# A change to a kernel

A Trainium2 kernel in raw Bass. Each change is traced through the code before it is run; then its result is given, and at the end why.

## The inputs

From the reference program:

~~~python
kernel_name = 'mk_adj_resnorm_d4_adj_r2_2fde83'
~~~

The reference program's inputs, by name, type and shape:

~~~text
x: float32 [16, 512, 128]
adj: float32 [512, 512]
L0_gnn_weight: float32 [128, 128]
L0_gnn_bias: float32 [128]
L1_gnn_w3_w: float32 [128, 256]
L1_gnn_w3_b: float32 [128]
L1_gnn_u3_w: float32 [128, 128]
L1_gnn_u3_b: float32 [128]
L1_gnn_w4_w: float32 [128, 256]
L1_gnn_w4_b: float32 [128]
L1_gnn_w5_w: float32 [128, 256]
L1_gnn_w5_b: float32 [128]
L1_gnn_u5_w: float32 [128, 128]
L1_gnn_u5_b: float32 [128]
L2_gnn_W: float32 [128, 128]
L2_gnn_b: float32 [128]
L3_gnn_W: float32 [2, 128, 128]
L3_gnn_e: float32 [1, 128]
L3_gnn_bias: float32 [128]
~~~

## The kernel

This version passes the check below. Parts that the changes do not touch are left out, as marked.

~~~python
from contextlib import ExitStack
import concourse.bass as bass
from concourse import mybir
P = 128
B, N, D = 16, 512, 128
T = N // P
STEPS = 5
EPS_NORM, EPS_LN = 1e-12, 1e-5
NEG = -9000000000000000.0
LOWEST = -3.0e38
COUNT_CAP = 200.0
F32 = mybir.dt.float32
F32R = mybir.dt.float32r
BF16 = mybir.dt.bfloat16
I32 = mybir.dt.int32
ALU = mybir.AluOpType
ACT = mybir.ActivationFunctionType
L0, L2, L3 = 0, STEPS + 1, STEPS + 2
UNITS = B * (STEPS + 3)
LAST = B * STEPS
AFTER = B * (STEPS + 1)
LOOP_FROM = 2 * B
LOOPS = STEPS - 2
STATE_LAG = 4
# ... lines 25 to 31 stand in the diff
    return B <= u < AFTER
# ... lines 33 to 39 stand in the diff
    return [u for u in NORMED if u + turn_lag(u) + LAGS[what][stage(u) != L0] == s]
def shared(n):
    return stage(n) == L0 or n == UNITS - 1 or len(norms_at(n + turn_lag(n) + LAGS["norm"][1], "norm")) == 2
SHARED = [u for u in NORMED if shared(u)]
# ... lines 44 to 49 left out
D_ROW_AT = B + 3
SUM_AT = 3
LATE_AT = 4
EXP_AT = VALUE_AT + 1
# ... lines 54 to 60 stand in the diff
def turns_at(s):
    found = []
    if is_inner(s - STATE_LAG):
        found.append(("state", s - STATE_LAG))
# ... lines 65 to 68 left out
    found += [("back", u) for u in norms_at(s, "split") if stage(u) in (L0, L2)]
    if s == BEFORE_AT:
        found.append(("before", 0))
# ... lines 72 to 85 left out
TURNS = [x for s in range(SLOTS) for x in turns_at(s)]
TURN_NO = {x: i for i, x in enumerate(TURNS)}
def read_by_act(turn):
    return turn[0] == "back" and stage(turn[1]) == L0
def reads(k):
    return sum(read_by_act(x) == read_by_act(TURNS[k]) for x in TURNS[:k + 1])
def nth(order, u):
    return order.index(u) + 1
def y_count(u):
    return u + 1 if u < B else u - B * STEPS + 1
def flat(v):
    return v.rearrange("p a n -> p (a n)")
def graph_layers(nc, x, adj, w0, b0, w3, b3, u3, ub3, w4, b4, w5, b5, u5, ub5, w2, b2, wl3, e, bl3, mix_dram, out):
    with ExitStack() as ctx:
        def sb(name, shape, dt=F32):
            return ctx.enter_context(nc.sbuf_tensor(name, shape, dt))
        def sem(name):
            return ctx.enter_context(nc.semaphore(name))
        def bank(name):
            return ctx.enter_context(nc.psum_tensor(name, [P, N], F32))
        res = sb("res", [P, B, T, D])
        nat_hi = sb("nat_hi", [P, B, T, D], F32R)
        nat_lo = sb("nat_lo", [P, B, T, D], F32R)
        feat = sb("feat", [P, B, N])
        adj_hi = sb("adj_hi", [P, T, N], F32R)
        adj_lo = sb("adj_lo", [P, T, N], F32R)
        eye_hi = sb("eye_hi", [P, T, N], F32R)
        eye_lo = sb("eye_lo", [P, T, N], F32R)
        later = sb("later", [P, T, N])
        with nc.sbuf_tensor("rows", [P, T, N], F32) as rows:
            pass
        with ExitStack() as again:
            def part(name, dt):
# ... lines 119 to 139 stand in the diff
        length = sb("length", [P, 4, T])
        stats = sb("stats", [P, 4, T, 6])
        mean_var = sb("mean_var", [P, RING, T, 2])
        rstd = sb("rstd", [P, RING, T])
        shift = sb("shift", [P, RING, T])
        e_last = sb("e_last", [P, 1])
        e_col = sb("e_col", [P, 1])
        row_sum, row_d, row_max, exp_sum, exp_inv, diag = (sb(n, [P, T]) for n in
                                                          ("row_sum", "row_d", "row_max", "exp_sum", "exp_inv", "diag"))
        before, upto, kcol = (sb(n, [P, 1]) for n in ("before", "upto", "kcol"))
        kcol_int = sb("kcol_int", [P, 1], I32)
        def as_bf16(a, b):
            return flat(feat[:, a:b, :]).bitcast(BF16)
        count = as_bf16(4, 6)
        mask = as_bf16(6, 8)
        late = mask
        chosen = feat[:, 8:12, :]
        mix = feat[:, 12:16, :]
        diag_d = feat[:, 10, :]
        d_row = feat[:, 11, :]
        kk_int = feat[:, 0, 0:P].bitcast(I32)
        kk = feat[:, 0, P:2 * P]
        owner = feat[:, 1, 0:P]
# ... lines 163 to 187 stand in the diff
        mask_made, neg_made, counted, owner_made = sem("mask_made"), sem("neg_made"), sem("counted"), sem("owner_made")
        owner_t_made, late_added = sem("owner_t_made"), sem("late_added")
        max_made, exp_made, mix_made = sem("max_made"), sem("exp_made"), sem("mix_made")
        count_made, diag_apart, diag_in, diag_m_made = sem("count_made"), sem("diag_apart"), sem("diag_in"), sem("diag_m_made")
        mix_stored, mix_loaded = sem("mix_stored"), sem("mix_loaded")
        x_hi_made, x_lo_first, x_lo_rest = sem("x_hi_made"), sem("x_lo_first"), sem("x_lo_rest")
        agg_done, agg_hi_made, agg_lo_made = sem("agg_done"), sem("agg_hi_made"), sem("agg_lo_made")
# ... lines 195 to 205 stand in the diff
        statted, aggregated = sem("statted"), sem("aggregated")
# ... lines 207 to 214 stand in the diff
                eng.wait_ge(normed, nth(SHARED, u))
            eng.wait_ge(normed_act, nth(NORMED, u))
        def run(eng, slot):
            for s in range(LOOP_FROM):
# ... lines 219 to 222 left out
            for s in range(LOOP_FROM + LOOPS * B, SLOTS):
                slot(s, lambda v: v)
        block = ctx.enter_context(nc.Block())
        @block.sync
# ... lines 227 to 240 stand in the diff
                sp.dma_start(raw[:, at:at + 2 * D], src).then_inc(param_in, 16)
            sp.dma_start(raw[:, RAW_U3:RAW_U3 + D], u3).then_inc(param_in, 16)
# ... lines 243 to 251 stand in the diff
            sp.dma_start(e_last[:, :], e[0:1, P - 1:P].to_broadcast([P, 1])).then_inc(param_in, 16)
            for b in range(5, B):
                load_x(b)
            sp.wait_ge(mix_made, T)
            sp.dma_start(mix_dram.rearrange("(p t) m -> p t m", t=T), mix).then_inc(mix_stored, 16)
            sp.wait_ge(mix_stored, 16)
            sp.wait_ge(l2_lo_made, T)
            sp.dma_start(later[:, :, :], mix_dram.rearrange("(p t) m -> p t m", t=T)).then_inc(mix_loaded, 16)
            sp.dma_start(diag[:, :], mix_dram.rearrange("n m -> (n m)")[0:N * N:N + 1]
                         .rearrange("(p t) -> p t", t=T), allow_slow_non_contiguous=True).then_inc(diag_in, 16)
            for u in range(UNITS - B, UNITS):
# ... lines 263 to 269 stand in the diff
            act.activation(nat_hi[:, 0, :, :], res[:, 0, :, :], ACT.Copy).then_inc(x_hi_made, 1)
# ... lines 271 to 279 stand in the diff
            def norm(n, first, end):
                i = NORMED.index(n)
                act.wait_ge(rstd_made, i + 1)
                act.wait_ge(shift_made, i + 1)
                for t in range(first, end):
                    last = act.activation(res[:, n % B, t, :], res[:, n % B, t, :], ACT.Identity,
                                          scale=rstd[:, i % RING, t:t + 1], bias=shift[:, i % RING, t:t + 1])
                if end == T:
                    last.then_inc(normed_act, 1)
            def slot(s, ahead):
                u = s - 2
                if is_step(u):
                    act.wait_ge(z_done, ahead(u - B + 1))
                    if u >= B + 2:
                        act.wait_ge(move_made, ahead(u - B - 1))
                    act.activation(gate_z[:, u % 2, :], gate_ps[u % 2][:, :], ACT.Sigmoid,
                                   bias=bias[:, B_Z:B_Z + 1]).then_inc(z_made, 1)
# ... lines 297 to 300 left out
                for n in norms_at(s, "back"):
                    if stage(n) == L0:
                        k = TURN_NO["back", n]
                        act.wait_ge(turned, k + 1)
                        if n in (4, 6, 8, 10, 12):
                            act.wait_ge(turned, TURN_NO["chosen", T - 1] + 1)
                        if n == 6:
                            act.wait_ge(late_added, T)
                        if n == 8:
                            act.wait_ge(turned, TURN_NO["value", T - 1] + 1)
# ... lines 311 to 314 left out
                        act.activation(feat[:, n, :], turn_ps[k % 2][:, :], ACT.Copy).then_inc(turn_read_act, 1)
                for n in norms_at(s, "norm"):
                    if stage(n) == L0:
                        norm(n, T // 2, T)
                if s < UNITS:
# ... lines 320 to 326 stand in the diff
                    if u >= B + 2:
                        act.wait_ge(state_made, ahead(u - B - 1))
                    act.activation(cand[:, u % 2, :], cand_ps[u % 2][:, :], ACT.Tanh,
                                   bias=bias[:, B_H:B_H + 1]).then_inc(cand_made, 1)
                for n in norms_at(s, "norm"):
# ... lines 332 to 350 stand in the diff
                    if s > B:
                        act.wait_ge(gate_done, ahead(s))
                    act.wait_ge(turn_read_act, min(s - B + 1, B) if s < 2 * B else B)
# ... lines 354 to 365 stand in the diff
                    if u > B:
                        act.wait_ge(cand_done, ahead(u - B))
                    act.activation(reset_hi[:, :], gate_r[:, u % 2, :], ACT.Copy).then_inc(reset_hi_made, 1)
                u = s - STATE_LAG
                if is_inner(u):
                    k = TURN_NO["state", u]
                    act.wait_ge(turned, ahead(k + 1))
                    act.wait_ge(agg_done, ahead(u + 1))
                    act.activation(nat_hi[:, u % B, :, :], turn_ps[k % 2][:, :].rearrange("p (t d) -> p t d", t=T),
                                   ACT.Copy).then_inc(state_hi_made, 1)
                for n in norms_at(s, "norm"):
                    if stage(n) != L0:
# ... lines 378 to 388 stand in the diff
                    act.activation(nat_hi[:, s + 3, :, :], res[:, s + 3, :, :], ACT.Copy).then_inc(x_hi_made, 1)
                k = s - ADJ_AT
                if 0 <= k < T:
                    n = TURN_NO["adj", k]
                    act.wait_ge(turned, n + 1)
                    act.activation(adj_hi[:, k, :], turn_ps[n % 2][:, :], ACT.Copy).then_inc(adj_hi_made, 1)
                k = s - SUM_AT
                if 0 <= k < T:
# ... lines 397 to 399 left out
                    act.activation(feat[:, 3, :], rows[:, k, :], ACT.Copy, accum_out=row_sum[:, k:k + 1]).then_inc(row_sum_made, 1)
                if s == 1:
                    act.wait_ge(mask_made, T)
                    act.wait_ge(const_made, consts)
                    act.activation(flat(mix), mask, ACT.Identity, scale=-NEG, bias=neg[:, 0:1]).then_inc(neg_made, 1)
                k = s - WEIGHTS_AT
# ... lines 406 to 413 stand in the diff
                if 0 <= k < T:
                    act.wait_ge(max_made, k + 1)
                    act.activation(mix[:, k, :], mix[:, k, :], ACT.Exp, bias=row_max[:, k:k + 1],
                                   accum_out=exp_sum[:, k:k + 1]).then_inc(exp_made, 1)
# ... lines 418 to 420 left out
                if 0 <= k < T:
                    act.wait_ge(agg_done, B)
                    act.wait_ge(l2_made, k + 1)
                    act.activation(eye_hi[:, k, :], later[:, k, :], ACT.Copy,
                                   scale=row_d[:, k:k + 1]).then_inc(l2_hi_made, 1)
                k = s - MIX_AT
                if 0 <= k < T:
                    n = TURN_NO["mix", k]
                    act.wait_ge(turned, n + 1)
# ... lines 430 to 433 left out
        def _(pool):
            steps = [0]
            def link(ins):
                steps[0] += 1
                ins.then_inc(chain_pool, 1)
                pool.wait_ge(chain_pool, steps[0])
# ... lines 440 to 456 left out
            def slot(s, ahead):
# ... lines 458 to 500 left out
                if s == LAST:
                    pool.wait_ge(mix_loaded, 16)
                    pool.affine_select(later[:, :, :], later[:, :, :], pattern=[[-1, T], [1, N]],
# ... lines 504 to 507 left out
        def _(dve):
            steps = [0]
            def link(ins):
                steps[0] += 1
                ins.then_inc(chain_dve, 1)
                dve.wait_ge(chain_dve, steps[0])
            def x_lo(b):
# ... lines 515 to 520 stand in the diff
            x_lo(0)
            for k in range(T):
# ... lines 523 to 531 stand in the diff
                    dve.wait_ge(turned, TURN_NO[key] + 1)
                    return turn_ps[TURN_NO[key] % 2]
                for n in norms_at(s, "back"):
                    if stage(n) == L2:
                        if n == AFTER:
                            dve.wait_ge(turn_read, reads(TURN_NO["diagonal", 0]))
                        dve.tensor_tensor(feat[:, n % B, :], turn_of("back", n)[:, :], diag_row[:, :],
                                          ALU.mult).then_inc(turn_read, 1)
                if s == BEFORE_AT + 1:
                    link(dve.tensor_copy(kk, kk_int))
                    link(dve.tensor_copy(kcol[:, :], kcol_int[:, :]))
                    dve.tensor_copy(before[:, :], turn_of("before", 0)[:, 0:1]).then_inc(turn_read, 1)
                    dve.wait_ge(turn_read, reads(TURN_NO["before", 0]))
                    link(dve.tensor_tensor(upto[:, :], before[:, :], count[:, T * N - 1:T * N], ALU.add))
                    link(dve.tensor_scalar(owner, kk, before[:, 0:1], None, ALU.is_gt))
                    link(dve.scalar_tensor_tensor(out=owner, in0=kk, scalar=upto[:, 0:1], in1=owner,
                                                  op0=ALU.is_le, op1=ALU.mult))
                    dve.tensor_copy(owner_b, owner).then_inc(owner_made, 1)
                    dve.tensor_scalar(count, count, before[:, 0:1], None, ALU.add).then_inc(count_made, 1)
                    dve.wait_ge(count_made, 1)
                    dve.tensor_tensor(count, count, mask, ALU.mult).then_inc(count_made, 1)
                if s == OWNER_AT + 1:
                    dve.tensor_copy(owner_t, turn_of("owner", 0)[:, 0:P]).then_inc(turn_read, 1)
                    dve.wait_ge(neg_made, 1)
                    dve.wait_ge(count_made, 2)
                    dve.tensor_scalar(late, count, float(P), None, ALU.is_gt).then_inc(owner_t_made, 1)
# ... lines 558 to 565 stand in the diff
                k = s - CHOSEN_AT - 1
                if 0 <= k < T:
                    dve.tensor_scalar(chosen[:, k, :], turn_of("chosen", k)[:, :], kcol[:, 0:1], e_col[:, 0:1],
                                      ALU.is_equal, ALU.mult).then_inc(turn_read, 1)
                k = s - VALUE_AT - 1
                if 0 <= k < T:
                    dve.wait_ge(late_added, k + 1)
                    dve.tensor_tensor_reduce(out=mix[:, k, :], in0=mix[:, k, :], in1=turn_of("value", k)[:, :],
                                             scale=1.0, scalar=LOWEST, op0=ALU.add, op1=ALU.max,
                                             accum_out=row_max[:, k:k + 1]).then_inc(turn_read, 1)
                    dve.wait_ge(turn_read, reads(TURN_NO["value", k]))
                    dve.tensor_scalar(row_max[:, k:k + 1], row_max[:, k:k + 1], -1.0, None, ALU.mult).then_inc(max_made, 1)
                if s == D_ROW_AT + 1:
                    dve.tensor_copy(d_row, turn_of("d_row", 0)[:, :]).then_inc(turn_read, 1)
                    dve.wait_ge(turn_read, reads(TURN_NO["d_row", 0]))
                if s == DIAGONAL_AT + 1:
                    dve.tensor_copy(diag_row[:, :], turn_of("diagonal", 0)[:, :]).then_inc(turn_read, 1)
                for n in norms_at(s, "add"):
                    i, b = NORMED.index(n), n % B
                    if stage(n) == L0:
# ... lines 586 to 592 stand in the diff
                        if is_step(n):
                            k = TURN_NO["result", n]
# ... lines 595 to 602 stand in the diff
                    if shared(n):
                        i = NORMED.index(n)
                        dve.wait_ge(rstd_made, i + 1)
                        for t in range(T // 2):
                            last = dve.tensor_scalar(res[:, n % B, t, :], res[:, n % B, t, :],
# ... lines 608 to 614 stand in the diff
                u = s - 2
                if is_step(u):
                    dve.wait_ge(cand_made, ahead(u - B + 1))
                    dve.tensor_tensor(cand[:, u % 2, :], cand[:, u % 2, :], feat[:, u % B, :],
                                      ALU.subtract).then_inc(diff_made, 1)
                    dve.wait_ge(diff_made, ahead(u - B + 1))
                    dve.wait_ge(z_made, ahead(u - B + 1))
                    dve.tensor_tensor(cand[:, u % 2, :], cand[:, u % 2, :], gate_z[:, u % 2, :],
                                      ALU.mult).then_inc(move_made, 1)
                u = s - 1
                if is_step(u):
                    dve.wait_ge(r_made, ahead(u - B + 1))
                    dve.tensor_tensor(gate_r[:, u % 2, :], gate_r[:, u % 2, :], feat[:, u % B, :],
                                      ALU.mult).then_inc(reset_made, 1)
                if is_step(s):
# ... lines 630 to 639 stand in the diff
                    dve.tensor_tensor(reset_lo[:, :], gate_r[:, u % 2, :], reset_hi[:, :].bitcast(F32),
                                      ALU.subtract).then_inc(reset_lo_made, 1)
                u = s - STATE_LAG
                if is_inner(u):
                    dve.wait_ge(state_hi_made, ahead(u - B + 1))
                    dve.tensor_tensor(nat_lo[:, u % B, :, :],
                                      turn_ps[TURN_NO["state", u] % 2][:, :].rearrange("p (t d) -> p t d", t=T),
                                      nat_hi[:, u % B, :, :].bitcast(F32), ALU.subtract).then_inc(turn_read, 1)
                for n in norms_at(s, "stats"):
                    i, b = NORMED.index(n), n % B
                    if is_step(n):
                        dve.wait_ge(turn_read, reads(TURN_NO["result", n]))
                    else:
                        dve.wait_ge(rows_read, y_count(n))
                    for t in range(T):
                        last = dve.bn_stats(stats[:, i % 4, t, :], res[:, b, t, :])
                    last.then_inc(statted, 1)
                    dve.wait_ge(statted, i + 1)
                    for t in range(T):
                        last = dve.bn_aggr(mean_var[:, i % RING, t, :], stats[:, i % 4, t, :])
                    last.then_inc(aggregated, 1)
# ... lines 661 to 670 stand in the diff
                    dve.scalar_tensor_tensor(out=shift[:, i % RING, :], in0=mean_var[:, i % RING, :, 0], scalar=-1.0,
                                             in1=rstd[:, i % RING, :], op0=ALU.mult, op1=ALU.mult).then_inc(shift_made, 1)
                k = s - ADJ_AT
                if 0 <= k < T:
                    dve.wait_ge(adj_hi_made, k + 1)
                    dve.tensor_tensor(adj_lo[:, k, :], turn_ps[TURN_NO["adj", k] % 2][:, :],
                                      adj_hi[:, k, :].bitcast(F32), ALU.subtract).then_inc(turn_read, 1)
                k = s - MIX_AT
                if 0 <= k < T:
                    dve.wait_ge(mix_hi_made, k + 1)
                    dve.tensor_tensor(adj_lo[:, k, :], turn_ps[TURN_NO["mix", k] % 2][:, :],
                                      adj_hi[:, k, :].bitcast(F32), ALU.subtract).then_inc(turn_read, 1)
# ... lines 683 to 692 left out
                if s == D_ROW_AT - 1:
                    dve.wait_ge(row_d_made, 1)
                    dve.wait_ge(turned, TURN_NO["value", T - 1] + 1)
                    for t in range(T):
                        last = dve.tensor_scalar(diag_d[:, t * P:(t + 1) * P], ident[:, :], row_d[:, t:t + 1], None, ALU.mult)
# ... lines 698 to 709 left out
                if s == DIAGONAL_AT - 1:
# ... lines 711 to 713 left out
                    for t in range(T):
                        last = dve.tensor_scalar(diag_m[:, t * P:(t + 1) * P], ident[:, :], diag[:, t:t + 1], None, ALU.mult)
# ... lines 716 to 718 left out
        def _(pe):
            pe.wait_ge(ident_made, 1)
            def turn_rows(to, m, k):
                for t in range(T):
                    last = pe.transpose(to[:, t * P:(t + 1) * P], m[:, t, k:k + T * (P - 1) + 1:T], ident[:, :])
                return last
            for t in range(T):
                pe.wait_ge(adj_in[t], 16)
                for k in range(T):
                    block = prep_ps[k][:, t * P:(t + 1) * P]
                    last = pe.transpose(block, rows[:, t, k:k + T * (P - 1) + 1:T], ident[:, :])
                    if k == t:
                        last = pe.matmul(block, ident[:, :], ident[:, :], start=False, stop=True,
                                         skip_group_check=True)
                    if t == T - 1:
                        last.then_inc(eye_turned, 1)
            def product(ps, w, hi, lo, start, stop):
# ... lines 736 to 741 stand in the diff
                else:
                    pe.wait_ge(rows_read, u - 2 + 1)
                product(cand_ps[u % 2][:, :], W_H, agg_hi[:, u % 2, :], agg_lo[:, u % 2, :], True, False)
            def slot(s, ahead):
                if s < UNITS:
# ... lines 747 to 749 left out
                        else:
                            pe.wait_ge(x_lo_rest, s - 1)
                    elif 2 * B <= s < AFTER:
# ... lines 753 to 760 stand in the diff
                        pe.wait_ge(l2_lo_made, T)
                    if s == AFTER + B:
                        pe.wait_ge(turn_read, reads(TURN_NO["mix", T - 1]))
                    m_hi, m_lo = (adj_hi, adj_lo) if is_step(s) or stage(s) == L3 else (eye_hi, eye_lo)
                    b, ps = s % B, agg_ps[s % 2][:, :]
                    for k in range(T):
                        if s == 0:
                            pe.wait_ge(eye_lo_made, k + 1)
                        pe.matmul(ps, nat_hi[:, b, k, :], m_hi[:, k, :], start=(k == 0), stop=False)
                        pe.matmul(ps, nat_hi[:, b, k, :], m_lo[:, k, :], start=False, stop=False)
                        last = pe.matmul(ps, nat_lo[:, b, k, :], m_hi[:, k, :], start=False, stop=(k == T - 1))
                    last.then_inc(agg_done, 1)
                u = s - 2
                if is_step(u):
# ... lines 775 to 817 stand in the diff
                    if k >= 2:
                        if read_by_act(TURNS[k - 2]):
                            pe.wait_ge(turn_read_act, reads(k - 2))
                        if k - 1 > sum(map(read_by_act, TURNS[:k - 1])):
                            pe.wait_ge(turn_read, ahead(sum(not read_by_act(x) for x in TURNS[:k - 1])))
                    if kind in ("state", "result"):
                        pe.wait_ge(state_made, ahead(i - B + 1))
                        for t in range(T):
                            last = pe.transpose(to[:, t * P:(t + 1) * P], feat[:, i % B, t * P:(t + 1) * P], ident[:, :])
                    elif kind == "back":
                        wait_normed(pe, i)
                        for t in range(T):
                            last = pe.transpose(to[:, t * P:(t + 1) * P], res[:, i % B, t, :], ident[:, :])
                    elif kind == "adj":
                        last = turn_rows(to, rows, i)
                    elif kind == "mix":
                        pe.wait_ge(diag_apart, 1)
                        last = turn_rows(to, later, i)
                    elif kind == "before":
                        pe.wait_ge(counted, 1)
                        last = pe.matmul(to[:, 0:1], tri, count[:, T * N - 1:T * N], start=True, stop=True)
                    elif kind == "owner":
                        pe.wait_ge(owner_made, 1)
                        last = pe.transpose(to[:, 0:P], owner, ident[:, :])
                    elif kind == "weights" and i == 0:
# ... lines 843 to 845 left out
                        last = pe.transpose(to[:, 3 * D:4 * D], raw2, ident[:, :])
                    elif kind == "weights":
                        pe.transpose(to[:, 0:D], raw[:, RAW_U3:RAW_U3 + D], ident[:, :])
                        last = pe.transpose(to[:, D:2 * D], raw[:, RAW_U5:RAW_U5 + D], ident[:, :])
                    elif kind == "chosen":
                        pe.wait_ge(count_made, 2)
                        last = pe.matmul(to[:, :], owner_b, count[:, i * N:(i + 1) * N], start=True, stop=True)
                    elif kind == "value":
                        pe.wait_ge(turn_read, reads(TURN_NO["chosen", i]))
                        last = pe.matmul(to[:, :], owner_t, chosen[:, i, :], start=True, stop=True)
                    elif kind == "d_row":
                        pe.wait_ge(diag_d_made, 1)
                        last = pe.matmul(to[:, :], ones[:, :], diag_d, start=True, stop=True)
                    elif kind == "diagonal":
                        pe.wait_ge(diag_m_made, 1)
                        last = pe.matmul(to[:, :], ones[:, :], diag_m[:, :], start=True, stop=True)
# ... lines 862 to 887 left out
~~~

## The check

Each version is built for the chip and then run in the instruction-level simulator with its race detector on. The run must end, and the outputs must be finite and agree with the reference within bounds. A version can fail by a data race, a semaphore race, a deadlock, NaN or inf, wrong values, a read of memory that it has not written, or a refusal by the build. The simulator fills memory that was never written with NaN and refuses most reads of bytes that still belong to an earlier tile. The race detector takes semaphore waits and drains, with what follows from them, as order. Queue order serves between TensorE's matmuls and transposes, except in the row-tile case below; on another engine it does not order a compute instruction's write after an earlier compute instruction's read, whatever the distance. It also counts as data races, when nothing orders them, two engines on one PSUM bank and 32-partition quadrant, reads included; two matmuls from different row tiles of one tiling mode into one bank and quadrant; and two Pool instructions in which different Q7 cores both read or both write the same 16 partitions, the cores being counted from each operand's start partition. A wait on an engine's compute instruction covers its earlier compute instructions. Most reads of SBUF or PSUM bytes last written under another tensor's name are refused, padding included.

## Change 1, to the kernel above

~~~diff
--- before.py
+++ after.py
@@ -25,7 +25,7 @@
 LAGS = {"turn": (0, 0), "add": (1, 1), "stats": (6, 1), "shift": (7, 2), "norm": (11, 3), "split": (12, 4),
         "back": (13, 5)}
 RING = 16
-SLOTS = UNITS + 2 + LAGS["norm"][1] + 1
+SLOTS = UNITS + 1 + LAGS["norm"][1] + 1
 def stage(u):
     return u // B
 def is_step(u):
@@ -33,7 +33,7 @@
 def is_inner(u):
     return B <= u < LAST
 def turn_lag(u):
-    return STATE_LAG if is_step(u) else 2
+    return STATE_LAG if is_step(u) else 2 if stage(u) == L0 else 1
 NORMED = sorted((u for u in range(UNITS) if not is_inner(u)), key=lambda u: (u + turn_lag(u), -u))
 SPLIT = [u for u in NORMED if stage(u) != L3]
 def norms_at(s, what):
@@ -54,7 +54,6 @@
 EYE_AT = B
 L2_ROWS_AT = D_ROW_AT + 1
 MIX_MADE_AT = B + 4
-W_SELF_AT = 2 * B - 1
 L2_AT = L2_ROWS_AT + 6
 MIX_AT = AFTER + 9
 DIAGONAL_AT = AFTER + 4
@@ -119,21 +118,26 @@
                 return again.enter_context(nc.sbuf_tensor(name, [P, N], dt))
             feat_hi, feat_lo, reset_hi, reset_lo = (part(n, F32R) for n in ("feat_hi", "feat_lo", "reset_hi", "reset_lo"))
         diag_m, diag_row = (sb(n, [P, N]) for n in ("diag_m", "diag_row"))
-        self_hi, self_lo = (sb(n, [P, N], F32R) for n in ("self_hi", "self_lo"))
         agg_hi = sb("agg_hi", [P, 2, N], F32R)
+        with nc.sbuf_tensor("agg_all", [P, 2, N], F32) as agg_all:
+            pass
         agg_lo = sb("agg_lo", [P, 2, N], F32R)
         gate_r = sb("gate_r", [P, 2, N])
         gate_z = sb("gate_z", [P, 2, N])
         cand = sb("cand", [P, 2, N])
-        W_R, W_ZR, W_H, W_L2, U_GATE, U_CAND, W_L0, W_L3 = range(8)
-        W_SELF = W_L0
-        w_hi = sb("w_hi", [P, 8, D], F32R)
-        w_lo = sb("w_lo", [P, 8, D], F32R)
-        w_self = sb("w_self", [P, D])
+        W_R, W_ZR, W_H, U_GATE, U_CAND = range(5)
+        w_hi = sb("w_hi", [P, 5, D], F32R)
+        w_lo = sb("w_lo", [P, 5, D], F32R)
+        W_L0, W_L2, W_L3, W_SELF = range(4)
+        w_all = sb("w_all", [P, 4, D])
+        C_L0, C_L2, C_L3 = range(3)
+        bias_in = sb("bias_in", [P, 3, D])
+        bias_parts = sb("bias_parts", [P, 3, D], F32R)
+        pick = sb("pick", [P, P], F32R)
         ident = sb("ident", [P, P])
         ones = sb("ones", [P, P])
-        B_L0, B_R, B_Z, B_H, B_L2, B_L3 = range(6)
-        bias = sb("bias", [P, 6])
+        B_R, B_Z, B_H = range(3)
+        bias = sb("bias", [P, 3])
         neg = sb("neg", [P, 1])
         cap = sb("cap", [P, 1])
         half = sb("half", [P, T])
@@ -163,25 +167,25 @@
         tri = feat[:, 2, P:P + P // 2].bitcast(BF16)
         raw = flat(gate_z[:, :, :])
         RAW_W3, RAW_W4, RAW_W5, RAW_U3, RAW_U5 = 0, 2 * D, 4 * D, 6 * D, 7 * D
-        raw0, raw_l3, raw2 = (cand[:, 0, i * D:(i + 1) * D] for i in range(3))
+        owner_t, raw_b, raw2 = (cand[:, 0, i * D:(i + 1) * D] for i in range(3))
         bias_raw = cand[:, 0, 3 * D:3 * D + 5]
         folded = cand[:, 1, 0:3 * D].rearrange("p (a d) -> p a d", a=3)
         square_out = cand[:, 1, 3 * D:4 * D]
-        owner_t = raw0
-        owner_b = raw_l3[:, 0:P // 2].bitcast(BF16)
+        owner_b = raw_b[:, 0:P // 2].bitcast(BF16)
         agg_ps = [bank(f"agg_ps{i}") for i in range(2)]
         gate_ps = [bank(f"gate_ps{i}") for i in range(2)]
         cand_ps = [bank(f"cand_ps{i}") for i in range(2)]
         turn_ps = [bank(f"turn_ps{i}") for i in range(2)]
         prep_ps = agg_ps + gate_ps
+        layer_ps = gate_ps + cand_ps
         first_in, param_in, stored = sem("first_in"), sem("param_in"), sem("stored")
         adj_in = [sem(f"adj_in{t}") for t in range(T)]
         x_in = [sem(f"x_in{b}") for b in range(B)]
         const_made, consts = sem("const_made"), 6
+        pick_made, bias_hi_made, bias_made = sem("pick_made"), sem("bias_hi_made"), sem("bias_made")
         chain_dve, chain_pool = sem("chain_dve"), sem("chain_pool")
         ident_made, eye_turned = sem("ident_made"), sem("eye_turned")
         eye_hi_made, eye_lo_made, eye_made = sem("eye_hi_made"), sem("eye_lo_made"), sem("eye_made")
-        w0_hi_made, w0_lo_made = sem("w0_hi_made"), sem("w0_lo_made")
         folded_made, w_hi_made = sem("folded_made"), sem("w_hi_made")
         adj_hi_made = sem("adj_hi_made")
         row_sum_made, row_d_made, diag_d_made, l2_made = sem("row_sum_made"), sem("row_d_made"), sem("diag_d_made"), sem("l2_made")
@@ -195,11 +199,11 @@
         gate_done = sem("gate_done")
         z_done, cand_done = sem("z_done"), sem("cand_done")
         feat_hi_made, feat_lo_made = sem("feat_hi_made"), sem("feat_lo_made")
-        r_made, y_made = sem("r_made"), sem("y_made")
+        r_made = sem("r_made")
         reset_made, reset_hi_made, reset_lo_made = sem("reset_made"), sem("reset_hi_made"), sem("reset_lo_made")
         z_made, cand_made = sem("z_made"), sem("cand_made")
         diff_made, move_made, state_made = sem("diff_made"), sem("move_made"), sem("state_made")
-        turned, by_rows = sem("turned"), sem("by_rows")
+        turned = sem("turned")
         turn_read, turn_read_act, rows_read = sem("turn_read"), sem("turn_read_act"), sem("rows_read")
         state_hi_made = sem("state_hi_made")
         squared, length_made, shift_made = sem("squared"), sem("length_made"), sem("shift_made")
@@ -207,8 +211,6 @@
         stats_made, rstd_made = sem("stats_made"), sem("rstd_made")
         normed, normed_act = sem("normed"), sem("normed_act")
         split_hi_made, split_lo_made = sem("split_hi_made"), sem("split_lo_made")
-        self_hi_made, self_lo_made = sem("self_hi_made"), sem("self_lo_made")
-        w_self_hi_made, w_self_lo_made = sem("w_self_hi_made"), sem("w_self_lo_made")
         l2_hi_made, l2_lo_made, mix_hi_made = sem("l2_hi_made"), sem("l2_lo_made"), sem("mix_hi_made")
         def wait_normed(eng, u):
             if shared(u):
@@ -227,14 +229,16 @@
         def _(sp):
             def col(v):
                 return v.rearrange("(d o) -> d o", o=1)
+            def row(v):
+                return v.rearrange("(o d) -> o d", o=1)
             def load_x(b):
                 sp.dma_start(res[:, b, :, :], x[b].rearrange("(p t) d -> p t d", t=T)).then_inc(x_in[b], 16)
             for t in range(T):
                 sp.dma_start(rows[:, t, :], adj.rearrange("(p t) m -> t p m", t=T)[t]).then_inc(adj_in[t], 16)
             load_x(0)
-            sp.dma_start(raw0, w0).then_inc(first_in, 16)
-            sp.dma_start(raw_l3, wl3[1]).then_inc(first_in, 16)
-            sp.dma_start(bias[:, B_L0:B_L0 + 1], col(b0)).then_inc(first_in, 16)
+            sp.dma_start(w_all[:, W_L0, :], w0).then_inc(first_in, 16)
+            for b, at in ((b0, C_L0), (b2, C_L2), (bl3, C_L3)):
+                sp.dma_start(bias_in[:, at, :], row(b).to_broadcast([P, D])).then_inc(first_in, 16)
             for b in range(1, 4):
                 load_x(b)
             for src, at in ((w3, RAW_W3), (w4, RAW_W4), (w5, RAW_W5)):
@@ -243,9 +247,8 @@
             sp.dma_start(raw[:, RAW_U5:RAW_U5 + D], u5).then_inc(param_in, 16)
             load_x(4)
             sp.dma_start(raw2, w2).then_inc(param_in, 16)
-            sp.dma_start(w_self[:, :], wl3[0]).then_inc(param_in, 16)
-            sp.dma_start(bias[:, B_L2:B_L2 + 1], col(b2)).then_inc(param_in, 16)
-            sp.dma_start(bias[:, B_L3:B_L3 + 1], col(bl3)).then_inc(param_in, 16)
+            sp.dma_start(w_all[:, W_SELF, :], wl3[0]).then_inc(param_in, 16)
+            sp.dma_start(w_all[:, W_L3, :], wl3[1]).then_inc(param_in, 16)
             for i, v in enumerate((b3, b4, b5, ub3, ub5)):
                 sp.dma_start(bias_raw[:, i:i + 1], col(v)).then_inc(param_in, 16)
             sp.dma_start(e_col[:, :], e.rearrange("o k -> k o")).then_inc(param_in, 16)
@@ -263,7 +266,7 @@
                 wait_normed(sp, u)
                 sp.dma_start(out[u % B].rearrange("(p t) d -> p t d", t=T), res[:, u % B, :, :]).then_inc(stored, 16)
             sp.wait_ge(stored, 16 * B)
-        PARAMS = 16 * 16
+        PARAMS = 15 * 16
         @block.scalar
         def _(act):
             act.wait_ge(x_in[0], 16)
@@ -271,9 +274,8 @@
             for k in range(T):
                 act.wait_ge(eye_turned, k + 1)
                 act.activation(eye_hi[:, k, :], prep_ps[k][:, :], ACT.Copy).then_inc(eye_hi_made, 1)
-            act.wait_ge(first_in, 48)
-            act.activation(w_hi[:, W_L0:W_L3 + 1, :], cand[:, 0, 0:2 * D].rearrange("p (a d) -> p a d", d=D),
-                           ACT.Copy).then_inc(w0_hi_made, 1)
+            act.wait_ge(first_in, 64)
+            act.activation(bias_parts[:, :, :], bias_in[:, :, :], ACT.Copy).then_inc(bias_hi_made, 1)
             for b in range(1, 3):
                 act.wait_ge(x_in[b], 16)
                 act.activation(nat_hi[:, b, :, :], res[:, b, :, :], ACT.Copy).then_inc(x_hi_made, 1)
@@ -320,7 +322,8 @@
                     act.wait_ge(agg_done, ahead(s + 1))
                     if s >= 2:
                         act.wait_ge(gate_done, ahead(s - 1))
-                    act.activation(agg_hi[:, s % 2, :], agg_ps[s % 2][:, :], ACT.Copy).then_inc(agg_hi_made, 1)
+                    act.activation((agg_hi if is_step(s) else agg_all)[:, s % 2, :], agg_ps[s % 2][:, :],
+                                   ACT.Copy).then_inc(agg_hi_made, 1)
                 u = s - 2
                 if is_step(u):
                     act.wait_ge(cand_done, ahead(u - B + 1))
@@ -332,19 +335,12 @@
                     if not shared(n):
                         norm(n, 0, T // 2)
                 u = s - 1
-                if 0 <= u < UNITS:
+                if is_step(u):
                     act.wait_ge(gate_done, ahead(u + 1))
                     if is_step(u - 2):
                         act.wait_ge(reset_lo_made, ahead(u - 2 - B + 1))
-                    elif u >= 2:
-                        act.wait_ge(by_rows, y_count(u - 2))
-                if is_step(u):
                     act.activation(gate_r[:, u % 2, :], gate_ps[u % 2][:, :], ACT.Sigmoid,
                                    bias=bias[:, B_R:B_R + 1]).then_inc(r_made, 1)
-                elif 0 <= u < UNITS:
-                    at = {L0: B_L0, L2: B_L2, L3: B_L3}[stage(u)]
-                    act.activation(gate_r[:, u % 2, :], gate_ps[u % 2][:, :], ACT.Identity,
-                                   bias=bias[:, at:at + 1]).then_inc(y_made, 1)
                 if is_step(s):
                     if s == B:
                         act.wait_ge(turned, TURN_NO["adj", T - 1] + 1)
@@ -354,12 +350,6 @@
                     if s >= 2 * B:
                         act.wait_ge(state_made, ahead(s - 2 * B + 1))
                     act.activation(feat_hi[:, :], feat[:, s % B, :], ACT.Copy).then_inc(feat_hi_made, 1)
-                elif UNITS - B <= s < UNITS:
-                    act.wait_ge(turn_read, reads(TURN_NO["back", s - B]))
-                    act.wait_ge(gate_done, s)
-                    act.activation(self_hi[:, :], feat[:, s % B, :], ACT.Copy).then_inc(self_hi_made, 1)
-                if s == W_SELF_AT:
-                    act.activation(w_hi[:, W_SELF, :], w_self[:, :], ACT.Copy).then_inc(w_self_hi_made, 1)
                 u = s - 1
                 if is_step(u):
                     act.wait_ge(reset_made, ahead(u - B + 1))
@@ -378,11 +368,11 @@
                         norm(n, T // 2, T)
                 for n in norms_at(s, "turn"):
                     if stage(n) == L0:
-                        act.wait_ge(by_rows, n + 1)
+                        act.wait_ge(gate_done, n + 1)
                         for t in range(T):
                             if n or t:
                                 act.wait_ge(squared, T * n + t)
-                            act.activation(square_out, cand_ps[n % 2][:, t * D:(t + 1) * D], ACT.Square,
+                            act.activation(square_out, layer_ps[n % 4][:, t * D:(t + 1) * D], ACT.Square,
                                            accum_out=length[:, n % 4, t:t + 1]).then_inc(squared, 1)
                 if s + 3 < B:
                     act.wait_ge(x_in[s + 3], 16)
@@ -406,8 +396,10 @@
                 if 0 <= k < 2:
                     n = TURN_NO["weights", k]
                     act.wait_ge(turned, n + 1)
-                    w = slice(0, 4) if k == 0 else slice(4, 6)
-                    cols = 4 * D if k == 0 else 2 * D
+                    w = slice(W_R, W_H + 1) if k == 0 else slice(U_GATE, U_CAND + 1)
+                    cols = 3 * D if k == 0 else 2 * D
+                    if k == 0:
+                        act.activation(w_all[:, W_L2, :], turn_ps[n % 2][:, cols:cols + D], ACT.Copy)
                     act.activation(w_hi[:, w, :], turn_ps[n % 2][:, 0:cols].rearrange("p (a d) -> p a d", d=D),
                                    ACT.Copy).then_inc(w_hi_made, 1)
                 k = s - EXP_AT
@@ -515,6 +507,9 @@
                 dve.wait_ge(x_hi_made, b + 1)
                 dve.tensor_tensor(nat_lo[:, b, :, :], res[:, b, :, :], nat_hi[:, b, :, :].bitcast(F32),
                                   ALU.subtract).then_inc(x_lo_first, 1)
+            link(dve.memset(pick[:, :].bitcast(F32), 0.0))
+            for row in (0, P // 4):
+                dve.memset(pick[row:row + 1, :].bitcast(F32), 1.0).then_inc(pick_made, 1)
             for t in range(T):
                 dve.wait_ge(adj_in[t], 16)
                 dve.tensor_scalar(mask[:, t * N:(t + 1) * N], rows[:, t, :], 0.0, None, ALU.is_gt).then_inc(mask_made, 1)
@@ -523,9 +518,10 @@
                 dve.wait_ge(eye_hi_made, k + 1)
                 dve.tensor_tensor(eye_lo[:, k, :], prep_ps[k][:, :], eye_hi[:, k, :].bitcast(F32),
                                   ALU.subtract).then_inc(eye_lo_made, 1)
-            dve.wait_ge(w0_hi_made, 1)
-            dve.tensor_tensor(w_lo[:, W_L0:W_L3 + 1, :], cand[:, 0, 0:2 * D].rearrange("p (a d) -> p a d", d=D),
-                              w_hi[:, W_L0:W_L3 + 1, :].bitcast(F32), ALU.subtract).then_inc(w0_lo_made, 1)
+            dve.wait_ge(bias_hi_made, 1)
+            low = slice(P // 4, P // 2)
+            dve.tensor_tensor(bias_parts[low, :, :], bias_in[low, :, :], bias_parts[low, :, :].bitcast(F32),
+                              ALU.subtract).then_inc(bias_made, 1)
             x_lo(1)
             def slot(s, ahead):
                 def turn_of(*key):
@@ -558,8 +554,8 @@
                 k = s - WEIGHTS_AT - 1
                 if 0 <= k < 2:
                     ps = turn_of("weights", k)
-                    w = slice(0, 4) if k == 0 else slice(4, 6)
-                    cols = 4 * D if k == 0 else 2 * D
+                    w = slice(W_R, W_H + 1) if k == 0 else slice(U_GATE, U_CAND + 1)
+                    cols = 3 * D if k == 0 else 2 * D
                     dve.wait_ge(w_hi_made, k + 1)
                     dve.tensor_tensor(w_lo[:, w, :], ps[:, 0:cols].rearrange("p (a d) -> p a d", d=D),
                                       w_hi[:, w, :].bitcast(F32), ALU.subtract).then_inc(turn_read, 1)
@@ -586,7 +582,7 @@
                         dve.wait_ge(length_made, n + 1)
                         for t in range(T):
                             last = dve.scalar_tensor_tensor(
-                                out=res[:, b, t, :], in0=cand_ps[n % 2][:, t * D:(t + 1) * D],
+                                out=res[:, b, t, :], in0=layer_ps[n % 4][:, t * D:(t + 1) * D],
                                 scalar=length[:, n % 4, t:t + 1], in1=res[:, b, t, :], op0=ALU.mult, op1=ALU.add)
                         last.then_inc(rows_read, 1)
                     else:
@@ -595,8 +591,8 @@
                             dve.wait_ge(turned, k + 1)
                             ps, read = turn_ps[k % 2], turn_read
                         else:
-                            dve.wait_ge(by_rows, y_count(n))
-                            ps, read = cand_ps[n % 2], rows_read
+                            dve.wait_ge(gate_done, n + 1)
+                            ps, read = layer_ps[n % 4], rows_read
                         dve.tensor_tensor(res[:, b, :, :], ps[:, :].rearrange("p (t d) -> p t d", t=T),
                                           res[:, b, :, :], ALU.add).then_inc(read, 1)
                 for n in norms_at(s, "norm"):
@@ -608,7 +604,7 @@
                                                      mean_var[:, i % RING, t, 0:1], rstd[:, i % RING, t:t + 1],
                                                      ALU.subtract, ALU.mult)
                         last.then_inc(normed, 1)
-                if s < UNITS:
+                if is_step(s):
                     dve.wait_ge(agg_hi_made, ahead(s + 1))
                     dve.tensor_tensor(agg_lo[:, s % 2, :], agg_ps[s % 2][:, :], agg_hi[:, s % 2, :].bitcast(F32),
                                       ALU.subtract).then_inc(agg_lo_made, 1)
@@ -630,10 +626,6 @@
                     dve.wait_ge(feat_hi_made, ahead(s - B + 1))
                     dve.tensor_tensor(feat_lo[:, :], feat[:, s % B, :], feat_hi[:, :].bitcast(F32),
                                       ALU.subtract).then_inc(feat_lo_made, 1)
-                if s == W_SELF_AT:
-                    dve.wait_ge(w_self_hi_made, 1)
-                    dve.tensor_tensor(w_lo[:, W_SELF, :], w_self[:, :], w_hi[:, W_SELF, :].bitcast(F32),
-                                      ALU.subtract).then_inc(w_self_lo_made, 1)
                 u = s - 1
                 if is_step(u):
                     dve.wait_ge(reset_hi_made, ahead(u - B + 1))
@@ -661,10 +653,6 @@
                     dve.wait_ge(aggregated, i + 1)
                     dve.tensor_scalar(mean_var[:, i % RING, :, 1], mean_var[:, i % RING, :, 1], EPS_LN, None,
                                       ALU.add).then_inc(stats_made, 1)
-                if UNITS - B <= s < UNITS:
-                    dve.wait_ge(self_hi_made, s - (UNITS - B) + 1)
-                    dve.tensor_tensor(self_lo[:, :], feat[:, s % B, :], self_hi[:, :].bitcast(F32),
-                                      ALU.subtract).then_inc(self_lo_made, 1)
                 for n in norms_at(s, "shift"):
                     i = NORMED.index(n)
                     dve.wait_ge(rstd_made, i + 1)
@@ -736,6 +724,36 @@
                 pe.matmul(ps, w_hi[:, w, :], hi, start=start, stop=False, skip_group_check=True)
                 pe.matmul(ps, w_lo[:, w, :], hi, start=False, stop=False, skip_group_check=True)
                 return pe.matmul(ps, w_hi[:, w, :], lo, start=False, stop=stop, skip_group_check=True)
+            def by_rows(ps, m, w, stop):
+                for t in range(T):
+                    last = pe.matmul(ps[:, t * P:(t + 1) * P], m[:, t * P:(t + 1) * P], w_all[:, w, :], start=False,
+                                     stop=stop, skip_group_check=True)
+                return last
+            def layer(u):
+                if AFTER <= u < AFTER + 2:
+                    pe.wait_ge(z_made, u - 2 - B + 1)
+                elif AFTER + 2 <= u < AFTER + 4:
+                    pe.wait_ge(cand_made, u - 4 - B + 1)
+                elif u >= 4:
+                    pe.wait_ge(rows_read, y_count(u - 4))
+                ps = layer_ps[u % 4]
+                w, c = {L0: (W_L0, C_L0), L2: (W_L2, C_L2), L3: (W_L3, C_L3)}[stage(u)]
+                if u == 0:
+                    pe.wait_ge(first_in, 64)
+                    pe.wait_ge(pick_made, 2)
+                    pe.wait_ge(bias_made, 1)
+                if u == AFTER:
+                    pe.wait_ge(w_hi_made, 1)
+                if u == UNITS - B:
+                    pe.wait_ge(param_in, 16 * 15)
+                pe.matmul(ps[:, :].rearrange("p (t d) -> p t d", t=T), pick[:, :],
+                          bias_parts[:, c:c + 1, :].to_broadcast([P, T, D]), start=True, stop=False,
+                          skip_group_check=True)
+                if stage(u) == L3:
+                    pe.wait_ge(turn_read, reads(TURN_NO["back", u - B]))
+                    by_rows(ps, feat[:, u % B, :], W_SELF, False)
+                pe.wait_ge(agg_hi_made, u + 1)
+                by_rows(ps, agg_all[:, u % 2, :], w, True).then_inc(gate_done, 1)
             def candidate(u, ahead):
                 if u >= B + 2:
                     pe.wait_ge(cand_made, ahead(u - 2 - B + 1))
@@ -753,8 +771,10 @@
                         pe.wait_ge(turn_read, ahead(reads(TURN_NO["state", s - B])))
                     else:
                         pe.wait_ge(split_lo_made, nth(SPLIT, s - B))
-                    if s >= 2:
-                        pe.wait_ge(agg_lo_made, ahead(s - 1))
+                    if is_step(s - 2):
+                        pe.wait_ge(agg_lo_made, ahead(s - 2 - B + 1))
+                    elif s >= 2:
+                        pe.wait_ge(agg_hi_made, s - 1)
                     if s == B:
                         pe.wait_ge(turn_read, reads(TURN_NO["adj", T - 1]))
                     if s == AFTER:
@@ -775,43 +795,23 @@
                     pe.wait_ge(reset_lo_made, ahead(u - B + 1))
                     product(cand_ps[u % 2][:, :], U_CAND, reset_hi[:, :], reset_lo[:, :], False, True).then_inc(cand_done, 1)
                 u = s - 1
-                if 0 <= u < UNITS:
+                gate = gate_ps[u % 2][:, :]
+                parts = agg_hi[:, u % 2, :], agg_lo[:, u % 2, :]
+                if is_step(u):
                     if is_step(u - 2):
                         pe.wait_ge(z_made, ahead(u - 2 - B + 1))
-                    elif u >= 2:
-                        pe.wait_ge(y_made, y_count(u - 2))
-                gate = gate_ps[u % 2][:, :]
-                parts = agg_hi[:, u % 2, :], agg_lo[:, u % 2, :]
-                if is_step(u):
+                    else:
+                        pe.wait_ge(rows_read, u - 4 + 1)
                     if u == B:
                         pe.wait_ge(turn_read, reads(TURN_NO["weights", 1]))
                     pe.wait_ge(feat_lo_made, ahead(u - B + 1))
                     product(gate, U_GATE, feat_hi[:, :], feat_lo[:, :], True, False)
-                    pe.wait_ge(agg_lo_made, ahead(u + 1))
+                    pe.wait_ge(agg_lo_made, ahead(u - B + 1))
                     product(gate, W_R, *parts, False, True).then_inc(gate_done, 1)
                     if u >= B + 2:
                         candidate(u, ahead)
                 elif 0 <= u < UNITS:
-                    w = {L0: W_L0, L2: W_L2, L3: W_L3}[stage(u)]
-                    if u == 0:
-                        pe.wait_ge(w0_lo_made, 1)
-                    if stage(u) == L3:
-                        pe.wait_ge(w_self_lo_made, 1)
-                        pe.wait_ge(self_lo_made, u - (UNITS - B) + 1)
-                        product(gate, W_SELF, self_hi[:, :], self_lo[:, :], True, False)
-                    pe.wait_ge(agg_lo_made, u + 1)
-                    product(gate, w, *parts, stage(u) != L3, True).then_inc(gate_done, 1)
-                u = s - 2
-                if 0 <= u < UNITS and not is_step(u):
-                    if is_step(u - 2):
-                        pe.wait_ge(cand_made, u - 2 - B + 1)
-                    elif u >= 2:
-                        pe.wait_ge(rows_read, y_count(u - 2))
-                    pe.wait_ge(y_made, y_count(u))
-                    for t in range(T):
-                        last = pe.transpose(cand_ps[u % 2][:, t * P:(t + 1) * P], gate_r[:, u % 2, t * P:(t + 1) * P],
-                                            ident[:, :])
-                    last.then_inc(by_rows, 1)
+                    layer(u)
                 for kind, i in turns_at(s):
                     k = TURN_NO[kind, i]
                     to = turn_ps[k % 2]
~~~

### Trace

1. The hunks, in order.
- SLOTS drops by one, and `turn_lag` becomes 1 for stages L2 and L3. W_SELF_AT goes.
- SBUF: `self_hi/lo` and `w_self` go. `agg_all` is opened and closed just before `agg_lo`. `w_hi/w_lo` shrink to 5. `w_all`, `bias_in`, `bias_parts` and `pick` are new. `owner_t` and `raw_b` are renamed slices of `cand[:,0]`.
- PSUM: `layer_ps = gate_ps + cand_ps`. Semaphores: `pick_made`, `bias_hi_made`, `bias_made` are new; `y_made`, `by_rows`, `w0_*` and `self_*` go.
- SP: first_in now has 4 DMAs and param_in 15.
- ACT: bias split; `agg_all` written in non-step slots; the Identity pass and self split go; squares read `layer_ps[n%4]`; W_L2 is copied to `w_all`.
- DVE: `pick` memsets, bias low part, adds from `layer_ps`, `agg_lo` only for steps.
- PE: `by_rows` and `layer` functions, new waits for agg and gate.

2. DMA counts. first_in: w0, b0, b2, bl3 give 64, and both ACT and PE wait for 64. param_in: 3 raw weights, u3, u5, w2, wl3[0], wl3[1] make 8, plus 5 biases, e_col and e_last make 15, so 240 equals PARAMS. PE waits `16 * 15` at u=112 before the first L3 use. Both waits are for full totals, so no partial count can meet them.

3. Does `agg_all` share bytes with `agg_lo` safely? Its block is released before `agg_lo` of the same size is opened, as `rows` does with the `part` tensors. Into the steps: layer(14) reads agg_all[:,0] in PE slot 15. DVE writes agg_lo[:,0] at s=16 after agg_hi_made 17, and ACT issued that after gate_done 15, which layer(14) raises. At s=17, gate_done 16 covers layer(15).

4. Out of the steps: at s=96 ACT writes agg_all[:,0], last agg_lo data of u=94. ACT's slot 96 first waits z_done for u=94. PE's candidate(94) runs in slot 95, as the `if u >= B + 2` line shows. The z product is in left-out lines, but its completion is z_done. PE completes matmuls in order, so gate_done 95 and z_done together cover the reads. At s=97 the same holds for u=95. Every PE read of agg_all follows agg_hi_made u+1, so the last name written is the one read.

5. agg_ps reuse. Slots 16 and 17 wait agg_hi_made 15 and 16, meeting ACT's read, and in slots 14 and 15 DVE no longer reads the bank. Slot 18 waits agg_lo_made 1, raised at DVE slot 16. Slots 96 and 97 wait 79 and 80. Slot 98 waits agg_hi_made 97. In the rolled slots 32 to 79 the step branch is taken throughout, with `ahead(s - 2 - B + 1)` matching one increment per step. The gate wait became `ahead(u - B + 1)`, the same renumbering.

6. layer_ps at the start. layer(0) and layer(1) write gate_ps, which held prep_ps[2] and [3]. bias_made comes after the eye_lo loop on DVE, so its wait covers DVE's reads, and bias_hi_made comes after ACT's eye_hi copies. cand_ps first appears at layer(2), with no earlier printed user. layer(4) waits rows_read 1: DVE's add of n=0, itself after length_made and so the squares.

7. Handover to the steps: u=16 writes gate_ps[0] after `rows_read, u - 4 + 1` = 13, i.e. n=12, and 12%4=0. u=17 waits 14, n=13, bank 1. candidate(16) waits 15, n=14, layer_ps[2]=cand_ps[0]; candidate(17) waits 16, n=15, cand_ps[1]. The adds of n=12 to 15 fall at DVE slots 15 to 18 and need only earlier PE layers.

8. Handover back: layer(96) waits z_made 79 (u=94, gate_ps[0]); layer(97) waits 80; layer(98) waits cand_made 79 (u=94, cand_ps[0]); layer(99) waits 80. layer(100) waits y_count(96)=17, the first L2 add after 16 L0 adds. ACT makes z and cand of 94 in slot 96, before PE slots 97 and 99 need them, so no cycle appears.

9. Does the shorter lag upset the normalization order? NORMED now has 96 with 93, 97 with 94, 98 with 95, at keys 97 to 99. `shared`, NORMED indices and SPLIT are all computed from the same lag. DVE slot 98 adds 96 then 93: gate_done 97 is from PE slot 97, and result 93 is turned in PE slot 97. Neither needs DVE slot 98. No two entries of one slot exceed two. The last norm is at 127+1+3=131, and SLOTS is 133, so it is reached.

10. Turn order: diagonal is at slot 100, back 96 at slot 101, and DVE reads them at 101 and 102. Results end at PE slot 99 and DVE slot 100, so reads follow turn order here. mix begins at 105; its place in `turns_at` is left out, but it meets a back turn every slot both before and after, shifted by one n. feat[:,0] is written at slot 102, long after the u=80 reads, and layer(112) waits `reads(TURN_NO["back", u - B])`.

11. Arithmetic of the layer. `pick` is 1 in partitions 0 and 32, so the bias matmul gives bias_parts[0] (high) plus bias_parts[32] (low). ACT writes all partitions and DVE replaces 32 to 63 by the difference. start=True covers the whole bank, so the four by_rows slices accumulate with start=False, as the PSUM page of the Trainium skill describes. `lhsT = agg[:, block]`, `rhs = w` gives nodes × features, the layout the old transposes produced. w2 comes from the same PSUM columns 3D:4D as W_L2 did.

12. Legality. fp32 operands on PE already occur with `ones` and `diag_d`. The broadcast moving operand has 512 columns, one bank. DVE's low-part operands all start at partition 32, one quadrant. Memset at partitions 0 and 32 follows a linked full memset, and PE waits pick_made 2. One point stays open: `pick` is F32R but written through an F32 view. Values 0 and 1 are exact in any rounding; the Trainium skill does not say whether a build check asks for the writer's dtype.

13. W_L2's ACT copy has no increment; the next ACT instruction's w_hi_made covers it, and PE waits that at AFTER. DVE reads the same bank only after w_hi_made, so turn_read frees both. owner_t and owner_b each lose a DMA that no longer exists. SBUF shrinks: self and w_hi/w_lo savings outweigh the new tensors.

14. Weighing: no unordered pair, unmet count or wrong term turned up. The riskiest access is ACT's agg_all[:,0] write at slot 96 over agg_lo, closed by `act.wait_ge(z_done, ahead(u - B + 1))`. The remaining doubt is the F32 write of `pick`. The forecast is a pass.

Verdict before the run: it passes the check (chance of passing: 80 in 100).

### Result

The version failed with a data race.

~~~text
RaceCondition: Single-core race (core 0)
WRITE(reset_hi) without proper synchronization with prior op READ(agg_hi) which is PE instruction #375, but this WRITE is only synchronized with PE instructions through #366.
Prior Instruction I-5301 :  PE Matmult out=[dt.float32@gate_ps0_set:[[512, 128], [1, 512]]] in=[dt.float32r@agg_hi_set:[[1024, 128], [1, 512]], dt.float32r@w_lo_set+128:[[640, 128], [1, 128]]] start_tensor_calc=False stop_tensor_calc=False tile_size=(128, 128) tile_position=(0, 0) 
Current Instruction I-444 : ACT Activation wait:S[reset_made]>=1 out=[dt.float32r@reset_hi_set:[[512, 128], [1, 512]]] in=[dt.float32@gate_r_set:[[1024, 128], [1, 512]], 0, 1, 0] func=ActivationFunctionType.Copy  update:S[reset_hi_made]++1
~~~

## Trying a fix

The message sets ACT's write of `reset_hi` against PE instruction #375, a read of `agg_hi` as the moving operand beside `w_lo` at +128, which is `W_ZR`. The write is ordered only through #366. The names differ, so their bytes overlap. `rows` and then four `part` tensors of 2 KiB each use one released 8 KiB. `diag_m` and `diag_row` retake the first 4 KiB; `self_hi` and `self_lo` used to retake the rest. Deleting them lets `agg_hi` land on `reset_hi` and `reset_lo`, both live in the steps; a wait would not save the values. The 4 KiB must stay reserved. Padded to 32 bytes, the old layout took about 212416 of about 212,800, and the new weight and bias tensors add 2048. `gate_r` is now idle before the steps, so `bias_in` and W_L0 can live there.

~~~diff
--- before.py
+++ after.py
@@ -119,4 +119,5 @@
             feat_hi, feat_lo, reset_hi, reset_lo = (part(n, F32R) for n in ("feat_hi", "feat_lo", "reset_hi", "reset_lo"))
         diag_m, diag_row = (sb(n, [P, N]) for n in ("diag_m", "diag_row"))
+        under_reset = sb("under_reset", [P, 2, N])
         agg_hi = sb("agg_hi", [P, 2, N], F32R)
         with nc.sbuf_tensor("agg_all", [P, 2, N], F32) as agg_all:
@@ -129,8 +130,9 @@
         w_hi = sb("w_hi", [P, 5, D], F32R)
         w_lo = sb("w_lo", [P, 5, D], F32R)
-        W_L0, W_L2, W_L3, W_SELF = range(4)
-        w_all = sb("w_all", [P, 4, D])
+        W_L2, W_L3, W_SELF = range(3)
+        w_all = sb("w_all", [P, 3, D])
+        w_first = gate_r[:, 0, 3 * D:4 * D]
         C_L0, C_L2, C_L3 = range(3)
-        bias_in = sb("bias_in", [P, 3, D])
+        bias_in = gate_r[:, 0, 0:3 * D].rearrange("p (a d) -> p a d", a=3)
         bias_parts = sb("bias_parts", [P, 3, D], F32R)
         pick = sb("pick", [P, P], F32R)
@@ -237,5 +239,5 @@
                 sp.dma_start(rows[:, t, :], adj.rearrange("(p t) m -> t p m", t=T)[t]).then_inc(adj_in[t], 16)
             load_x(0)
-            sp.dma_start(w_all[:, W_L0, :], w0).then_inc(first_in, 16)
+            sp.dma_start(w_first, w0).then_inc(first_in, 16)
             for b, at in ((b0, C_L0), (b2, C_L2), (bl3, C_L3)):
                 sp.dma_start(bias_in[:, at, :], row(b).to_broadcast([P, D])).then_inc(first_in, 16)
@@ -727,5 +729,5 @@
             def by_rows(ps, m, w, stop):
                 for t in range(T):
-                    last = pe.matmul(ps[:, t * P:(t + 1) * P], m[:, t * P:(t + 1) * P], w_all[:, w, :], start=False,
+                    last = pe.matmul(ps[:, t * P:(t + 1) * P], m[:, t * P:(t + 1) * P], w, start=False,
                                      stop=stop, skip_group_check=True)
                 return last
@@ -738,5 +740,5 @@
                     pe.wait_ge(rows_read, y_count(u - 4))
                 ps = layer_ps[u % 4]
-                w, c = {L0: (W_L0, C_L0), L2: (W_L2, C_L2), L3: (W_L3, C_L3)}[stage(u)]
+                w, c = {L0: (w_first, C_L0), L2: (w_all[:, W_L2, :], C_L2), L3: (w_all[:, W_L3, :], C_L3)}[stage(u)]
                 if u == 0:
                     pe.wait_ge(first_in, 64)
@@ -752,5 +754,5 @@
                 if stage(u) == L3:
                     pe.wait_ge(turn_read, reads(TURN_NO["back", u - B]))
-                    by_rows(ps, feat[:, u % B, :], W_SELF, False)
+                    by_rows(ps, feat[:, u % B, :], w_all[:, W_SELF, :], False)
                 pe.wait_ge(agg_hi_made, u + 1)
                 by_rows(ps, agg_all[:, u % 2, :], w, True).then_inc(gate_done, 1)
~~~

`under_reset` takes the place of `self_hi` and `self_lo`, so `agg_hi` starts past the old `rows`. Moving 2048 bytes into `gate_r` brings the counted total back to the old one. The first step write of `gate_r` waits for gate_done 17, which PE raises after layer(15) and after its wait on `bias_made`; that orders all reads of the borrowed slices. The main risk is a later fault this race hid, at the return to the plain layers or in the values. Chance of passing: 77 in 100.

The patched version passed the check.

The pass confirms that reserving the bytes under `reset_hi` and `reset_lo` cures the overlap; the patched version was not run on a chip. No wait was added. The 4 KiB per partition under `under_reset` hold `reset_hi` and `reset_lo` in the steps, so only the name `under_reset` is unused there. The 2048 bytes counted above for the new tensors are a net figure: 5632 bytes come in, and `w_self` and the shrunk `w_hi` and `w_lo` give back 3584. The borrowing of `gate_r` passed only together with it, and neither that hunk nor the space total was tested alone.

## Why change 1 failed

The rule comes from the code: a tensor whose context is closed gives its bytes to the next ones opened. `diag_m` and `diag_row` are used after the steps, and the self pair only in the last stage, so separate lifetimes, kept in order by waits, protected the step tensors beneath them.

A chip would be harmed (not run). At s=17 `reset_lo` of u=16 replaces u=17's `agg_hi[:, 1]`. At s=18 PE first waits `pe.wait_ge(reset_lo_made, ahead(u - B + 1))`, then reads that half in `product(gate, W_R, *parts, False, True)`.

The trace in hindsight. Step 13 stopped short at "SBUF shrinks: self and w_hi/w_lo savings outweigh the new tensors". The sum holds (7.5 KiB out, 5.5 KiB in), but the removal was treated as space alone, with no check of what moved into the vacated bytes. Of that saving, the 4 KiB of the self pair was not free to take, which is why the patched version also moves 2 KiB into `gate_r`.

Step 3 had the needed idiom, since it says the `agg_all` block is released "as `rows` does with the `part` tensors". It never asked which tensors lie over the parts, though the allocation lines are printed.

Step 5 passed the gate wait as "the same renumbering" without asking whether `agg_hi[:, 1]` still held its data after `reset_lo`. Step 14's "no unordered pair" is therefore false, and its riskiest access was the wrong one.

To carry over. Where tensors are laid over closed contexts by order of allocation, removing or resizing one can shift every later tensor; recompute the offsets after the edit and compare the lifetimes of each new overlapping pair.
